# A change to a kernel

A Trainium2 kernel in raw Bass. Each change is traced through the code before it is run; then its result is given, and at the end why.

## The inputs

From the reference program:

~~~python
kernel_name = 'mk_cond_seq_d1_seqx_r4_96e6b1'
~~~

The reference program's inputs, by name, type and shape:

~~~text
x: float32 [8, 512, 256]
cond_1024: float32 [8, 256]
L0_cond_Wc: float32 [256, 1536]
L0_cond_bc: float32 [1536]
L0_cond_Wq: float32 [256, 256]
L0_cond_bq: float32 [256]
L0_cond_Wk: float32 [256, 256]
L0_cond_bk: float32 [256]
L0_cond_Wv: float32 [256, 256]
L0_cond_bv: float32 [256]
L0_cond_Wo: float32 [256, 256]
L0_cond_bo: float32 [256]
L0_cond_W1: float32 [256, 1024]
L0_cond_b1: float32 [1024]
L0_cond_W2: float32 [1024, 256]
L0_cond_b2: float32 [256]
~~~

## The kernel

This version passes the check below. Parts that the changes do not touch are left out, as marked.

~~~python
from contextlib import ExitStack
import concourse.bass as bass
from concourse import mybir
F32 = mybir.dt.float32
F32R = mybir.dt.float32r
BF16 = mybir.dt.bfloat16
ALU = mybir.AluOpType
ACT = mybir.ActivationFunctionType
AXX = mybir.AxisListType.X
NB, S, H = 8, 512, 256
NH, DH = 16, 16
MLP = 4 * H
P = 128
KC = H // P
TT = S // P
JT = MLP // P
QPARTS = (0, 0, 1, 1, 0, 2)
KPARTS = (0, 1, 0, 1, 2, 0)
NSLOT = len(QPARTS)
MROW = NSLOT * DH
KROWS = MROW + 2
G = 4
NG = NH // G
STEPS = NG * TT
EPS = 1e-5
QK_BANKS = (4, 5, 2, 3)
C_BLOCKS = (1, 1) + (3,) * (STEPS - 3) + (4,)
TURN_BLOCKS, QK_BLOCKS, V_BLOCKS = (1, 1), (0, 1, 0, 1), (0, 1, 0, 1)
UP_BLOCKS, DOWN_BLOCKS = (1, 1, 1), (2, 2, 2, 2, 2, 0, 0, 0)
assert sum(map(sum, (C_BLOCKS, TURN_BLOCKS, QK_BLOCKS, V_BLOCKS, UP_BLOCKS, DOWN_BLOCKS))) == NH * TT
HALF, EXTRA = NH * TT // 2, 8
OLD_BLOCKS = (5, 5, 5, 5, 4) + (0,) * (STEPS - 5)
NEW_BLOCKS = (0,) * 5 + (3,) * 3 + (4,) * (STEPS - 8)
OLD_TURN = 4
assert HALF + EXTRA + sum(OLD_BLOCKS) == NH * TT and OLD_TURN < STEPS // 2
WO_AT, LN2_AT, TURN_AT = 2, 5, 5
HB, HR = 2, 3
SH1, SC1, G1, SH2, SC2, G2 = range(6)
def dit_block(nc, x, c, Wc, bc, Wq, bq, Wk, bk, Wv, bv, Wo, bo, W1, b1, W2, b2, out,
              c6_scr, parts_scr, y_scr, r_scr):
    with ExitStack() as ctx:
        def sb(name, shape, dt=F32):
            return ctx.enter_context(nc.sbuf_tensor(name, shape, dt))
        def sem(name):
            return ctx.enter_context(nc.semaphore(name))
        ps = ctx.enter_context(nc.psum_tensor("ps", [P, 8, 512], F32))
        wqkvo = [sb(f"wqkvo_{n}", [P, 4, KC, H], F32R) for n in ("hi", "lo")]
        w1 = [sb(f"w1_{n}", [P, KC, MLP], F32R) for n in ("hi", "lo")]
        w2 = [sb(f"w2_{n}", [P, JT, H], F32R) for n in ("hi", "lo")]
        bo_b = sb("bo_b", [P, H])
        b2_b = sb("b2_b", [P, H])
        bias_t = sb("bias_t", [P, 3 * KC + JT])
        bqk = bias_t[:, 0:2 * KC].rearrange("p (n c) -> p n c", n=2)
        bv_t = bias_t[:, 2 * KC:3 * KC]
        b1_t = bias_t[:, 3 * KC:]
        ident = sb("ident", [P, P])
        mhalf = sb("mhalf", [P, TT])
        warm = sb("warm", [P, 2])
        mod = sb("mod", [P, 12, NB])
        xa = sb("xa", [P, TT, H])
        xn = [xa, sb("xn2", [P, TT, H])]
        stats = [sb(f"stats{n}", [P, TT, 6]) for n in (1, 2)]
        mv = [sb(f"mv{n}", [P, TT, 2]) for n in (1, 2)]
        vare = [sb(f"vare{n}", [P, TT]) for n in (1, 2)]
        rstd = [sb(f"rstd{n}", [P, TT]) for n in (1, 2)]
        z1 = sb("z", [P, KC, S])
        z = [z1, z1]
        zh = [sb(f"zh{n}", [P, KC, S], F32R) for n in (1, 2)]
        zl = [sb(f"zl{n}", [P, KC, S], F32R) for n in (1, 2)]
        qst = [sb(f"qst{n}", [P, NH, S], BF16) for n in (0, 1)]
        kst = [sb(f"kst{n}", [P, NH, S], BF16) for n in (0, 1)]
        stage = qst[1][:].rearrange("p h s -> p (h s)").bitcast(F32).rearrange("p (n f) -> p n f", n=2)
        mlp_stage = kst[1][:].rearrange("p h s -> p (h s)").bitcast(F32)
        vaug = [sb(f"vaug{n}", [P, TT, NH, 2 * DH]) for n in (0, 1)]
        wc_half = [vaug[0][:].rearrange("p t h d -> p (t h d)")[:, 0:6 * H],
                   qst[0][:].rearrange("p h s -> p (h s)").bitcast(F32)[:, 0:6 * H]]
        mx = sb("mx", [P, TT, NH])
        mrow = sb("mrow", [NH, 2, S], BF16)
        prob = sb("prob", [P, 2, G, S])
        prob_flat = prob[:].rearrange("p n g s -> p (n g s)")
# ... lines 81 to 83 left out
        rb = sb("rb", [P, KC, S])
        den = rb[:, 0, 0:NH * S // P]
        rec = rb[:, 1, 0:NH * S // P]
        ysb = rb
        yh, yl = zh[0], zl[0]
# ... lines 89 to 120 left out
        v_done = sem("v_done")
        vaug_done = sem("vaug_done")
        s_done = sem("s_done")
        max_done = sem("max_done")
        mt_done = sem("mt_done")
        mrow_done = sem("mrow_done")
        m_loaded = sem("m_loaded")
        half_turned, half_rows, half_loaded = sem("half_turned"), sem("half_rows"), sem("half_loaded")
        st_done = sem("st_done")
        exp_done = sem("exp_done")
# ... lines 131 to 156 left out
        def schedule(step, engine):
            for i in (-2, -1, 0, 1):
                step(i, i % 2)
            with engine.Fori(2, 5, 2) as i:
                step(i, 0)
                step(i + 1, 1)
            for i in (6, 7, 8):
                step(i, i % 2)
        def runs(i, lag):
            return not isinstance(i, int) or 0 <= i + lag < NB
        def later(i, lag, n):
            return not isinstance(i, int) or i + lag >= n
        def final(b):
            return isinstance(b, int) and b == NB - 1
        def z_of(n, b):
            return rb if n == 1 and final(b) else z[n]
        def zh_of(n, b):
            return zh[0] if final(b) else zh[n]
        def zl_of(n, b):
            return zl[0] if final(b) else zl[n]
        def xn_of(n, b):
            return xd if n == 1 and final(b) else xn[n]
        def x1_of(b):
            return xa if final(b) else x1
        def c_blocks(i, s):
            return (OLD_BLOCKS[s], NEW_BLOCKS[s]) if isinstance(i, int) and i == 0 else (0, C_BLOCKS[s])
        def tail_blocks(i):
            new = NEW_BLOCKS if isinstance(i, int) and i == 0 else C_BLOCKS
            return NH * TT - sum(map(sum, (new, TURN_BLOCKS, QK_BLOCKS, V_BLOCKS)))
        def early(i):
            return isinstance(i, int) and i < 0
        block = ctx.enter_context(nc.Block())
        @block.sync
        def _(sp):
# ... lines 191 to 211 left out
            def step(i, par):
                if runs(i, 2) and later(i, 2, 1) and not early(i) or early(i) and not later(i, 2, 1):
                    b = i + 3 if early(i) else i + 2
                    sp.wait_ge(tp_done[0], b)
                    sp.dma_start(xa[:], x[bass.ds(b, 1)].rearrange("o (t p) f -> p (o t) f", p=P)).then_inc(xa_loaded, 16)
# ... lines 217 to 221 left out
                if runs(i, -1):
                    if later(i, -1, 1):
                        sp.wait_ge(o_gated, i - 1)
                    sp.dma_start(gm[:], c6_scr[bass.ds(i - 1, 1), G2 * H:(G2 + 1) * H].broadcast_to([P, H])).then_inc(gm_loaded, 16)
                def load_maxima(first, last, loaded):
                    for n in range(2):
                        sp.dma_start(qst[1 - par][MROW + n:MROW + n + 1, first:last, :],
                                     mrow[0:last - first, n, :]).then_inc(loaded, 16)
                if runs(i, 0) and not later(i, 0, 1):
                    sp.wait_ge(mrow_done, 2)
                    for n in range(2):
                        sp.dma_start(qst[par][MROW + n:MROW + n + 1, NH // 2:NH, :], mrow[0:NH // 2, n, :]).then_inc(m_loaded, 16)
                if runs(i, 0):
                    for g in range(NG):
                        sp.wait_ge(y_evac, NG * i + g + 1)
                        sp.dma_start(y_scr[G * g:G * (g + 1)].rearrange("h r s -> (h r) s"), ysb[:, g % 2, :]).then_inc(y_written[g % 2], 16)
                    for n in range(2):
                        sp.wait_ge(y_written[n], 32 * i + 32)
                    sp.dma_start(den, y_scr[:, DH, :].rearrange("h (a s) -> h a s", s=NH * S // P)).then_inc(den_loaded, 16)
                    sp.wait_ge(xg_done, i + 1)
                    for k in range(KC):
                        sp.dma_start(yc[:, k, :], y_scr[8 * k:8 * k + 8, 0:DH, :]).then_inc(yc_loaded, 16)
                def write_parts(b, j):
                    sp.wait_ge(part_l, 4 * b + j + 1)
                    m = j % 2
                    sp.dma_start(parts_scr[j // 2, :, m * P:(m + 1) * P, :].rearrange("n p s -> p n s"),
                                 parts[:, j, :, :]).then_inc(parts_written[j // 2], 16)
                def load_stack(b, w):
                    sp.wait_ge(parts_written[w], 32 * b + 32)
                    for slot in range(NSLOT):
                        stk, which = (qst, QPARTS) if w == 0 else (kst, KPARTS)
                        sp.dma_start(stk[par][slot * DH:(slot + 1) * DH, :, :],
                                     parts_scr[w, which[slot]].rearrange("(h d) s -> d h s", d=DH)).then_inc(stack_loaded, 16)
                if early(i) and later(i, 2, 1):
                    sp.wait_ge(c6_written, 16)
                    sp.wait_ge(prep_pe, 4)
                    sp.wait_ge(w_split, 4)
                    sp.wait_ge(const_set, 6)
                if runs(i, 2):
                    write_parts(i + 2, 0)
                    write_parts(i + 2, 1)
                    if early(i):
                        load_stack(i + 2, 0)
                if runs(i, 0):
                    sp.wait_ge(rec_done, i + 1)
                    sp.dma_start(r_scr.rearrange("h (a s) -> (h a) s", s=NH * S // P), rec).then_inc(r_written, 16)
                if runs(i, 2):
                    write_parts(i + 2, 2)
# ... lines 270 to 274 left out
                if runs(i, 2):
                    if not early(i):
                        load_stack(i + 2, 0)
                    load_stack(i + 2, 1)
                if early(i) and runs(i, 1):
                    sp.wait_ge(half_rows, 2)
                    load_maxima(0, NH // 2, half_loaded)
                elif runs(i, 1):
                    sp.wait_ge(mrow_done, 2 * i + 4)
                    load_maxima(0, NH, m_loaded)
                if runs(i, -1):
                    sp.wait_ge(o_done, i)
# ... lines 287 to 290 left out
        def _(pool):
            pool.memset(ident[:], 0.0).then_inc(ident_set, 1)
            pool.wait_ge(ident_set, 1)
            pool.affine_select(out=ident[:], in_=ident[:], compare_op=ALU.not_equal, fill=1.0, base=0,
                               pattern=[[-1, P]], channel_multiplier=1).then_inc(ident_set, 1)
            pool.memset(warm[:], 0.0).then_inc(warm_set, 1)
# ... lines 297 to 302 left out
            def mlp_weights():
                pool.wait_ge(w_split, 4)
                pool.tensor_tensor(w1[1][:].rearrange("p c f -> p (c f)"), mlp_stage[:, 0:2048],
                                   w1[0][:].rearrange("p c f -> p (c f)").bitcast(F32), ALU.subtract).then_inc(const_set, 1)
                pool.tensor_tensor(w2[1][:].rearrange("p c f -> p (c f)"), mlp_stage[:, 2048:4096],
                                   w2[0][:].rearrange("p c f -> p (c f)").bitcast(F32), ALU.subtract).then_inc(const_set, 1)
                pool.wait_ge(const_set, 6)
                pool.memset(kst[1][MROW:KROWS, :, :], -1.0).then_inc(const_set, 1)
            def norm(n, b):
                pool.wait_ge(stat_done[n], 3 * b + 3)
                pool.tensor_tensor(rstd[n][:], vare[n][:], mhalf[:], ALU.pow).then_inc(rstd_done[n], 1)
            def z_lo(n, b):
                pool.wait_ge(zh_done[n], 2 * b + 2)
                pool.tensor_tensor(zl[n][:], z[n][:], zh[n][:].bitcast(F32), ALU.subtract).then_inc(zl_done[n], 1)
            def step(i, par):
                if runs(i, -1) and not final(i - 1):
                    norm(1, i - 1)
                if runs(i, 2):
                    norm(0, i + 2)
                if early(i) and not later(i, 2, 1):
                    pool.wait_ge(prep_pe, 2)
                    pool.memset(vaug[0][:, :, :, DH:], 1.0).then_inc(const_set, 1)
                def add_b2():
                    pool.wait_ge(gm_loaded, 16 * i)
                    pool.wait_ge(yh_done, i)
                    pool.wait_ge(yl_done, i)
                    pool.tensor_tensor(gbias, gm[:], b2_b[:], ALU.mult).then_inc(gb2_done, 1)
                    pool.wait_ge(gb2_done, i)
                    pool.wait_ge(xn_done[1], i)
                    pool.tensor_tensor(x1_of(i - 1)[:], x1_of(i - 1)[:], gbias.unsqueeze(1).broadcast_to([P, TT, H]),
                                       ALU.add).then_inc(x1g_done, 1)
                if runs(i, -1) and not final(i - 1):
                    add_b2()
                if runs(i, 0):
                    pool.wait_ge(ga_loaded, 16 * i + 16)
                    if later(i, 0, 1):
                        pool.wait_ge(x1g_done, i)
                    pool.tensor_tensor(gbias, ga[:], bo_b[:], ALU.mult).then_inc(gbo_done, 1)
                    pool.wait_ge(gbo_done, i + 1)
                    pool.wait_ge(xd_loaded, 16 * i + 16)
                    pool.tensor_tensor(xd[:], xd[:], gbias.unsqueeze(1).broadcast_to([P, TT, H]), ALU.add).then_inc(xg_done, 1)
                if runs(i, 2):
                    b = i + 2
                    for j in range(4):
                        if j == 2 and runs(i, -1):
                            z_lo(1, i - 1)
                        pool.wait_ge(part_m, 4 * b + j + 1)
                        pool.tensor_tensor(parts[:, j, 2, :], rest[:, j % 2, :], parts[:, j, 1, :], ALU.subtract).then_inc(part_l, 1)
                    if early(i) and later(i, 2, 1):
                        mlp_weights()
                if runs(i, -1):
                    b = i - 1
                    for j in range(JT):
                        pool.wait_ge(hh_done, JT * b + j + 1)
                        pool.tensor_tensor(hl[:, j % HR, :], hb[:, j % HB, :], hh[:, j % HR, :].bitcast(F32), ALU.subtract).then_inc(hl_done, 1)
                        if final(i) and j == LN2_AT:
                            norm(1, i)
                        if final(b) and j == JT // 2:
                            add_b2()
            schedule(step, pool)
        @block.scalar
        def _(act):
# ... lines 365 to 367 left out
            def load_table(func):
                act.activation(warm[:, 1:2], warm[:, 0:1], func)
# ... lines 370 to 384 left out
            def evacuate_y(b, g):
                act.wait_ge(pv_done, STEPS * b + TT * g + TT)
                if g >= 2:
                    act.wait_ge(y_written[g % 2], 32 * b + 16)
                elif later(b, 0, 1):
                    act.wait_ge(yn_done, b)
                act.activation(ysb[:, g % 2, :], ps[:, 4 + g % 2, :], ACT.Copy).then_inc(y_evac, 1)
            def step(i, par):
                if runs(i, 0):
                    for w in range(2):
                        act.wait_ge(parts_written[w], 32 * (i + 2) if runs(i, 1) else 32 * NB)
                    for s in range(STEPS):
                        for p in range(2):
                            act.wait_ge(st_done, 32 * i + 2 * s + p + 1)
                            if s >= 2:
                                act.wait_ge(pv_done, STEPS * i + s - 1)
                            elif later(i, 0, 1):
                                act.wait_ge(pv_done, STEPS * i)
                            act.activation(prob[:, s % 2, 2 * p:2 * p + 2, :], ps[:, 2 * p:2 * p + 2, :], ACT.Exp,
                                           scale=1.0 / DH).then_inc(exp_done, 1)
                        if s >= 5 and s % TT == 1:
                            evacuate_y(i, s // TT - 1)
                if runs(i, 2):
                    if not later(i, 2, 1):
                        act.wait_ge(prep_dve, 7)
                    modulate(0, i + 2, 2, SH1, SC1)
                if runs(i, 0):
                    evacuate_y(i, NG - 1)
                if runs(i, -1) and not final(i - 1):
                    modulate(1, i - 1, 0, SH2, SC2)
                if runs(i, 2):
                    b = i + 2
                    for j in range(4):
                        act.wait_ge(qk_done, 4 * b + j + 1)
                        if j % 2 == 0 and later(i, 2, 1) and not runs(i, 0):
                            act.wait_ge(parts_written[j // 2], 32 * b)
                        act.activation(parts[:, j, 0, :], ps[:, QK_BANKS[j], :], ACT.Identity,
                                       bias=bqk[:, j // 2, j % 2:j % 2 + 1]).then_inc(part_h, 1)
                    for n in range(2):
                        act.wait_ge(v_done, 2 * b + n + 1)
                        act.activation(vaug[par][:, 2 * n:2 * n + 2, :, 0:DH],
                                       ps[:, 4 + n, :].rearrange("p (t h d) -> p t h d", t=2, d=DH), ACT.Copy).then_inc(vaug_done, 1)
                if early(i) and not later(i, 2, 1):
                    act.wait_ge(wmlp_loaded, 64)
                    act.activation(w1[0][:].rearrange("p c f -> p (c f)"), mlp_stage[:, 0:2048], ACT.Copy).then_inc(w_split, 1)
                    act.activation(w2[0][:].rearrange("p c f -> p (c f)"), mlp_stage[:, 2048:4096], ACT.Copy).then_inc(w_split, 1)
                if runs(i, -1):
                    b = i - 1
                    if not final(b):
                        load_table(ACT.Gelu)
                    for j in range(JT):
                        act.wait_ge(w1_done, JT * b + j + 1)
                        if j >= HB or final(b):
                            act.wait_ge(hl_done, JT * b + j - HB + 1)
                        else:
                            act.wait_ge(zl_done[1], i)
                        act.activation(hb[:, j % HB, :], ps[:, 4 + j % 2, :], ACT.Gelu, bias=b1_t[:, j:j + 1]).then_inc(gelu_done, 1)
                    if runs(i, 1):
                        load_table(ACT.Exp)
                    if final(i):
                        modulate(1, i, 6, SH2, SC2)
            schedule(step, act)
        @block.tensor
        def _(pe):
            def three(out_, ah, al, bh, bl, start, stop=True):
                for n, (a, b) in enumerate(((ah, bh), (ah, bl), (al, bh))):
                    m = pe.matmul(out_, a, b, start=start and n == 0, stop=stop and n == 2, skip_group_check=True)
                return m
            pe.wait_ge(ident_set, 2)
            pe.wait_ge(c_loaded, 16)
            for k in range(KC):
                m = pe.transpose(ps[:, 0, k * NB:(k + 1) * NB], stage[0:NB, 1, k * P:(k + 1) * P], ident[0:NB, 0:NB])
            m.then_inc(prep_pe, 1)
            pe.wait_ge(prep_dve, 3)
            pe.wait_ge(wc_loaded, 16 * KC)
            for n in range(3):
                for k in range(KC):
                    m = pe.matmul(ps[0:NB, 1 + n, :], z[0][:, 1, k * NB:(k + 1) * NB], wc_half[k][:, n * 512:(n + 1) * 512],
                                  start=k == 0, stop=k == KC - 1)
            m.then_inc(prep_pe, 1)
            pe.wait_ge(prep_dve, 4)
            for n in range(12):
                m = pe.transpose(ps[:, 4, n * NB:(n + 1) * NB], stage[0:NB, 1, 256 + n * P:256 + (n + 1) * P], ident[0:NB, 0:NB])
            m.then_inc(prep_pe, 1)
            pe.wait_ge(bias_loaded, 64)
            nb = 3 * KC + JT
            pe.transpose(ps[:, 5, 0:nb], stage[0:nb, 1, 1792:1920], ident[0:nb, 0:nb]).then_inc(prep_pe, 1)
            def transposes(n, b, bank):
                pe.wait_ge(xn_done[n], b + 1)
                for k in range(KC):
                    for t in range(TT):
                        m = pe.transpose(ps[:, bank + k, t * P:(t + 1) * P], xn_of(n, b)[:, t, k * P:(k + 1) * P], ident[:])
                m.then_inc(tp_done[n], 1)
            block_at = [0]
            def scores(i, par, blocks, banks=(6, 7)):
                for _ in range(blocks if runs(i, 1) else 0):
                    n = block_at[0]
                    block_at[0] = (n + 1) % (NH * TT)
                    h, t = n // TT, n % TT
                    if n >= len(banks):
                        pe.wait_ge(max_done, 64 * (i + 1) + n - len(banks) + 1)
                        if early(i) and n == HALF:
                            pe.wait_ge(half_rows, 2)
                    elif n == 0:
                        pe.wait_ge(stack_loaded, 192 * (i + 2))
                        if later(i, 1, 1):
                            pe.wait_ge(mrow_done, 2 * (i + 1))
                    pe.matmul(ps[:, banks[n % len(banks)], :], qst[1 - par][0:MROW, h, t * P:(t + 1) * P], kst[1 - par][0:MROW, h, :],
                              start=True, stop=True).then_inc(s_done, 1)
            def turn_maxima(i, first=0, last=NH, turned=mt_done):
                if runs(i, 1):
                    pe.wait_ge(max_done, 64 * (i + 1) + TT * last)
                    for t in range(TT):
                        m = pe.transpose(ps[0:last - first, 6, t * P:(t + 1) * P], mx[:, t, first:last], ident[:])
                    m.then_inc(turned, 1)
            def pv(b, par, s):
                g, kt = s // TT, s % TT
                pe.wait_ge(exp_done, 32 * b + 2 * s + 2)
                if kt == 0:
                    if g >= 2:
                        pe.wait_ge(y_evac, NG * b + g - 1)
                    elif later(b, 0, 1):
                        pe.wait_ge(x1_gated, b)
                for q in range(G):
                    m = pe.matmul(ps[32 * q:32 * q + 32, 4 + g % 2, :], vaug[par][:, kt, G * g + q, :], prob[:, s % 2, q, :],
                                  start=kt == 0, stop=kt == TT - 1, skip_group_check=True)
                m.then_inc(pv_done, 1)
            def transposed_scores(b, par, s, p):
                g, kt = s // TT, s % TT
                for q in (2 * p, 2 * p + 1):
                    m = pe.matmul(ps[:, q, :], kst[par][0:KROWS, G * g + q, kt * P:(kt + 1) * P],
                                  qst[par][0:KROWS, G * g + q, :], start=True, stop=True)
                m.then_inc(st_done, 1)
            def first_transposed(b, par):
                if later(b, 0, 1):
                    pe.wait_ge(m_loaded, 32 * (b + 1))
                else:
                    pe.wait_ge(half_loaded, 32)
                pe.wait_ge(part_l, 4 * (b + 2) if runs(b, 1) else 4 * NB)
                if later(b, 0, 2):
                    pe.wait_ge(o_gated, b - 1)
                for p in range(2):
                    transposed_scores(b, par, 0, p)
            def step(i, par):
                has_b, has_c, has_a, has_mlp = runs(i, 1), runs(i, 0), runs(i, 2), runs(i, -1)
                others = (lambda n: 0) if early(i) else (lambda n: n)
                if has_c:
                    if not later(i, 0, 1):
                        pe.wait_ge(const_set, 7)
                        first_transposed(i, par)
                    pe.wait_ge(vaug_done, 2 * (i + 2) if has_b else 2 * NB)
                    for s in range(STEPS):
                        old, new = c_blocks(i, s)
                        def between(first, last):
                            scores(i - 1, 1 - par, min(last, old) - first)
                            scores(i, par, min(last, old + new) - max(first, old))
                        if s == STEPS // 2 and not later(i, 0, 1):
                            pe.wait_ge(m_loaded, 32)
                        for p in range(2):
                            if s:
                                pe.wait_ge(exp_done, 32 * i + 2 * s - 1 + p)
                                transposed_scores(i, par, s, p)
                            between(p, p + 1)
                        if s:
                            pv(i, par, s - 1)
                        between(2, old + new)
                        if s == OLD_TURN and not later(i, 0, 1):
                            turn_maxima(i - 1, NH // 2, NH)
                    pe.wait_ge(exp_done, 32 * (i + 1))
                if has_a:
                    if later(i, 2, 1) and not has_c:
                        pe.wait_ge(rest_done, 4 * (i + 2))
                    transposes(0, i + 2, 2)
                if has_c:
                    pv(i, par, STEPS - 1)
                scores(i, par, others(TURN_BLOCKS[0]))
                if has_mlp and not final(i - 1):
                    transposes(1, i - 1, 0)
                scores(i, par, others(TURN_BLOCKS[1]))
                if has_a:
                    b = i + 2
                    if not later(i, 2, 1):
                        pe.wait_ge(w_split, 2)
                        pe.wait_ge(prep_dve, 7)
                    for w in range(2):
                        for m in range(2):
                            if w == 0 and has_c:
                                pe.wait_ge(y_evac, NG * (i + 1) + m - 1)
                            for k in range(KC):
                                if w == 0 and m == 0:
                                    pe.wait_ge(zh_done[0], 2 * b + k + 1)
                                for n in range(2):
                                    pe.matmul(ps[:, QK_BANKS[2 * w + m], :], wqkvo[n][:, w, k, m * P:(m + 1) * P], zh[0][:, k, :],
                                              start=k == 0 and n == 0, stop=False)
                        pe.wait_ge(zl_done[0], b + 1)
                        for m in range(2):
                            for k in range(KC):
                                last = pe.matmul(ps[:, QK_BANKS[2 * w + m], :], wqkvo[0][:, w, k, m * P:(m + 1) * P], zl[0][:, k, :],
                                                 start=False, stop=k == KC - 1)
                            last.then_inc(qk_done, 1)
                            scores(i, par, others(QK_BLOCKS[2 * w + m]))
                    for t in range(TT):
                        if t % 2 == 0:
# ... lines 588 to 592 left out
                        if t % 2:
                            m.then_inc(v_done, 1)
                        scores(i, par, others(V_BLOCKS[t]))
                else:
                    scores(i, par, others(sum(QK_BLOCKS + V_BLOCKS)))
                def wo_products(bank):
                    pe.wait_ge(yh_done, i + 1)
                    for t in range(TT):
                        f = slice(t * P, (t + 1) * P)
                        for k in range(KC):
                            for n in range(2):
                                pe.matmul(ps[:, bank + t // 2, (t % 2) * H:(t % 2 + 1) * H], yh[:, k, f], wqkvo[n][:, 3, k, :],
                                          start=k == 0 and n == 0 and t % 2 == 0, stop=False, skip_group_check=True)
                    if not final(i):
                        first_transposed(i + 1, 1 - par)
                    pe.wait_ge(yl_done, i + 1)
                    for t in range(TT):
                        f = slice(t * P, (t + 1) * P)
                        for k in range(KC):
                            m = pe.matmul(ps[:, bank + t // 2, (t % 2) * H:(t % 2 + 1) * H], yl[:, k, f], wqkvo[0][:, 3, k, :],
                                          start=False, stop=k == KC - 1, skip_group_check=True)
                        if t % 2:
                            m.then_inc(wo_done, 1)
                if has_mlp:
                    b = i - 1
                    def up(j):
                        if j >= 2:
                            pe.wait_ge(gelu_done, JT * b + j - 1)
                        else:
                            if j == 0:
                                pe.wait_ge(zh_done[1], 2 * i)
                            if final(b):
                                pe.wait_ge(gelu_done, JT * b)
                            elif has_a:
                                pe.wait_ge(vaug_done, 2 * (i + 3) + j - 1)
                            else:
                                pe.wait_ge(y_evac, NG * (i + 1) + j - 1)
                        f = slice(j * P, (j + 1) * P)
                        for k in range(KC):
                            for n in range(2):
                                pe.matmul(ps[:, 4 + j % 2, :], w1[n][:, k, f], zh_of(1, b)[:, k, :], start=k == 0 and n == 0, stop=False)
                        if j == 0:
                            pe.wait_ge(zl_done[1], i)
                        for k in range(KC):
                            m = pe.matmul(ps[:, 4 + j % 2, :], w1[0][:, k, f], zl_of(1, b)[:, k, :], start=False, stop=k == KC - 1)
                        m.then_inc(w1_done, 1)
                    def down(j):
                        pe.wait_ge(hl_done, JT * b + j + 1)
                        if j == 0:
                            pe.wait_ge(rest_done, 4 * (i + 3) if has_a else 4 * NB)
                            if final(b):
                                pe.wait_ge(o_gated, b)
                        for t in range(TT):
                            f = slice(t * P, (t + 1) * P)
                            m = three(ps[:, t, 0:H], hh[:, j % HR, f], hl[:, j % HR, f], w2[0][:, j, :], w2[1][:, j, :],
                                      j == 0, j == JT - 1)
                        m.then_inc(w2_done, 1)
                    for j in range(3):
                        up(j)
                        scores(i, par, UP_BLOCKS[j])
                    for j in range(JT):
                        down(j)
                        scores(i, par, DOWN_BLOCKS[j])
                        if j == 5:
                            turn_maxima(i)
                        if j + 3 < JT:
                            up(j + 3)
                        if final(i) and j == WO_AT:
                            wo_products(6)
                        if final(i) and j == TURN_AT:
                            pe.wait_ge(x1_gated, NB)
                            transposes(1, i, 6)
                elif early(i):
                    scores(i, par, HALF, (6, 7, 0, 1))
                    turn_maxima(i, 0, NH // 2, half_turned)
                    scores(i, par, EXTRA)
                else:
                    scores(i, par, tail_blocks(i))
                    turn_maxima(i)
                if has_c and not final(i):
                    if has_mlp:
                        pe.wait_ge(gelu_done, JT * i)
                    elif has_a:
                        pe.wait_ge(vaug_done, 2 * (i + 3))
                    wo_products(4)
            schedule(step, pe)
        @block.vector
        def _(dve):
            dve.wait_ge(prep_act, 1)
            e = z[0][:, 0, 0:KC * NB]
            dve.tensor_scalar(e, e, 1.0, None, ALU.add).then_inc(prep_dve, 1)
            dve.wait_ge(prep_dve, 1)
            dve.reciprocal(z[0][:, 0, 64:64 + KC * NB], e).then_inc(prep_dve, 1)
            dve.wait_ge(prep_dve, 2)
            dve.tensor_tensor(z[0][:, 1, 0:KC * NB], ps[:, 0, 0:KC * NB], z[0][:, 0, 64:64 + KC * NB], ALU.mult).then_inc(prep_dve, 1)
            def statistics(n, b, src, t):
                if t == 0:
                    if later(b, 0, 1):
                        dve.wait_ge(xn_done[n], b)
                    if n == 1:
                        dve.wait_ge(x1_done, b + 1)
                    else:
                        dve.wait_ge(xa_loaded, 16 * (b + 1))
                m = dve.bn_stats(stats[n][:, t, :], src[:, t, :])
                if t == TT - 1:
                    m.then_inc(stat_done[n], 1)
            def variance(n, b):
                dve.wait_ge(stat_done[n], 3 * b + 1)
                dve.memset(vare[n][:], EPS)
                for t in range(TT):
                    m = dve.bn_aggr(mv[n][:, t, :], stats[n][:, t, :])
                m.then_inc(stat_done[n], 1)
                dve.wait_ge(stat_done[n], 3 * b + 2)
                dve.tensor_tensor(vare[n][:], mv[n][:, :, 1], vare[n][:], ALU.add).then_inc(stat_done[n], 1)
            def normalise(n, b, src, t):
                if t == 0:
                    dve.wait_ge(rstd_done[n], b + 1)
                    if n == 1 and later(b, 0, 1) and not final(b):
                        dve.wait_ge(out_written, 16 * b)
                    dve.wait_ge(stat_done[n], 3 * b + 3)
                m = dve.tensor_scalar(xn_of(n, b)[:, t, :], src[:, t, :], mv[n][:, t, 0:1], rstd[n][:, t:t + 1],
                                      ALU.subtract, ALU.mult)
                if t == TT - 1:
                    m.then_inc(xn_done[n], 1)
            def norm_piece(n, b, src, k):
                if k < TT:
                    statistics(n, b, src, k)
                elif k == TT:
                    variance(n, b)
                elif k > TT:
                    normalise(n, b, src, k - TT - 1)
# ... lines 724 to 730 left out
            for t in range(TT):
                normalise(0, 0, xa, t)
            dve.wait_ge(prep_pe, 3)
            dve.tensor_copy(mod[:].rearrange("p n b -> p (n b)"), ps[:, 4, 0:12 * NB]).then_inc(prep_dve, 1)
            dve.wait_ge(prep_dve, 5)
            for n in (SC1, SC2):
                m = dve.tensor_scalar(mod[:, 2 * n:2 * n + 2, :], mod[:, 2 * n:2 * n + 2, :], 1.0, None, ALU.add)
            m.then_inc(prep_dve, 1)
            dve.wait_ge(wqkvo_loaded, 64)
            dve.tensor_copy(wqkvo[0][:].rearrange("p n c f -> p (n c f)"), stage[:, 0, :]).then_inc(w_split, 1)
            dve.wait_ge(w_split, 1)
            dve.tensor_tensor(wqkvo[1][:].rearrange("p n c f -> p (n c f)"), stage[:, 0, :],
                              wqkvo[0][:].rearrange("p n c f -> p (n c f)").bitcast(F32), ALU.subtract).then_inc(w_split, 1)
            dve.wait_ge(prep_pe, 4)
            dve.tensor_copy(bias_t[:], ps[:, 5, 0:3 * KC + JT]).then_inc(prep_dve, 1)
            dve.wait_ge(prep_dve, 7)
            block_at = [0]
            def row_max(i, blocks, banks=(6, 7)):
                if not runs(i, 1):
                    return
                for _ in range(blocks):
                    n = block_at[0]
                    block_at[0] = (n + 1) % (NH * TT)
                    if n == 0 and later(i, 1, 1):
                        dve.wait_ge(mt_done, i + 1)
                    dve.wait_ge(s_done, 64 * (i + 1) + n + 1)
                    h, t = n // TT, n % TT
                    dve.tensor_reduce(mx[:, t, h:h + 1], ps[:, banks[n % len(banks)], :], AXX, ALU.max).then_inc(max_done, 1)
            def z_hi(n, b):
                for k in range(KC):
                    dve.wait_ge(z_done[n], 2 * b + k + 1)
                    dve.tensor_copy(zh_of(n, b)[:, k, :], z_of(n, b)[:, k, :]).then_inc(zh_done[n], 1)
            def z_lo(n, b):
                dve.wait_ge(zh_done[n], 2 * (b + 1))
                dve.tensor_tensor(zl_of(n, b)[:], z_of(n, b)[:], zh_of(n, b)[:].bitcast(F32), ALU.subtract).then_inc(zl_done[n], 1)
            def maxima_rows(i, heads=NH, turned=mt_done, done=mrow_done):
                if not runs(i, 1):
                    return
                if turned is mt_done:
                    dve.wait_ge(mt_done, i + 2)
                    if later(i, 1, 1):
                        dve.wait_ge(m_loaded, 32 * (i + 1))
                    else:
                        dve.wait_ge(half_loaded, 32)
                else:
                    dve.wait_ge(turned, 1)
                dve.tensor_copy(mrow[0:heads, 0, :], ps[0:heads, 6, :]).then_inc(done, 1)
                dve.wait_ge(done, 2 * (i + 1) + 1)
                dve.tensor_tensor(mrow[0:heads, 1, :], ps[0:heads, 6, :], mrow[0:heads, 0, :], ALU.subtract).then_inc(done, 1)
            def step(i, par):
                has_b, has_c, has_a, has_mlp = runs(i, 1), runs(i, 0), runs(i, 2), runs(i, -1)
                others = (lambda n: 0) if early(i) else (lambda n: n)
                ln2 = {2: (0, 1), 3: (2, 3), 4: (4,), 7: (5, 6), 8: (7, 8)}
                ln1 = {5: (0, 1), 6: (2, 3), 9: (4,), 12: (5, 6), 13: (7, 8)}
                for s in range(STEPS):
                    old, new = c_blocks(i, s)
                    for n in range(max(4, old)):
                        if has_c and n < old:
                            row_max(i - 1, 1)
                        elif has_c and n < old + new:
                            row_max(i, 1)
                        if n < 2:
                            if has_mlp and not final(i - 1):
                                for k in ln2.get(s, ())[n:n + 1]:
                                    norm_piece(1, i - 1, x1, k)
                            if has_a and later(i, 2, 1):
                                for k in ln1.get(s, ())[n:n + 1]:
                                    norm_piece(0, i + 2, xa, k)
                    if s == OLD_TURN and has_c and not later(i, 0, 1):
                        maxima_rows(i - 1, NH // 2)
                row_max(i, others(TURN_BLOCKS[0]))
                if has_a:
                    z_hi(0, i + 2)
                    z_lo(0, i + 2)
                row_max(i, others(TURN_BLOCKS[1]))
                if has_mlp and not final(i - 1):
                    z_hi(1, i - 1)
                    if not has_a:
                        z_lo(1, i - 1)
                def rest_of(b, j):
                    dve.wait_ge(part_h, 4 * b + j + 1)
                    if j >= 2:
                        dve.wait_ge(part_l, 4 * b + j - 1)
                    dve.scalar_tensor_tensor(out=rest[:, j % 2, :], in0=ps[:, QK_BANKS[j], :], scalar=bqk[:, j // 2, j % 2:j % 2 + 1],
                                             in1=parts[:, j, 0, :], op0=ALU.add, op1=ALU.subtract).then_inc(rest_done, 1)
                    dve.wait_ge(rest_done, 4 * b + j + 1)
                    dve.tensor_copy(parts[:, j, 1, :], rest[:, j % 2, :]).then_inc(part_m, 1)
                for j in range(4):
                    if j == 3:
                        row_max(i, others(QK_BLOCKS[3] + sum(V_BLOCKS[0:2])))
                    if has_a:
                        rest_of(i + 2, j)
# ... lines 823 to 825 left out
                    if j < 3:
                        row_max(i, others(QK_BLOCKS[j]))
                row_max(i, others(sum(V_BLOCKS[2:4])))
                def y_norm(part):
                    if part == 0:
# ... lines 831 to 833 left out
                    if part == 1:
                        dve.wait_ge(v_done, 2 * (i + 3) if has_a else 2 * NB)
                        dve.wait_ge(yn_done, i + 1)
                        for k in range(KC):
                            m = dve.tensor_scalar(yh[:, k, :], yc[:, k, :], bv_t[:, k:k + 1], None, ALU.add)
                        m.then_inc(yh_done, 1)
                    if part == 2:
                        dve.wait_ge(yh_done, i + 1)
                        for k in range(KC):
                            m = dve.scalar_tensor_tensor(out=yl[:, k, :], in0=yc[:, k, :], scalar=bv_t[:, k:k + 1],
                                                         in1=yh[:, k, :].bitcast(F32), op0=ALU.add, op1=ALU.subtract)
                        m.then_inc(yl_done, 1)
                def residual(wo_out):
                    dve.wait_ge(wo_done, 2 * (i + 1))
                    dve.wait_ge(xg_done, i + 1)
                    if later(i, 0, 1) and not final(i):
                        dve.wait_ge(o_done, i)
                    dve.tensor_tensor(x1_of(i)[:], wo_out.rearrange("p n (t f) -> p (n t) f", t=2),
                                      ga[:].unsqueeze(1).broadcast_to([P, TT, H]), ALU.mult).then_inc(x1_gated, 1)
                    dve.wait_ge(x1_gated, i + 1)
                    dve.tensor_tensor(x1_of(i)[:], x1_of(i)[:], xd[:], ALU.add).then_inc(x1_done, 1)
                if has_mlp:
                    b = i - 1
                    row_max(i, UP_BLOCKS[0])
                    for j in range(JT):
                        dve.wait_ge(gelu_done, JT * b + j + 1)
                        if j >= HR:
                            dve.wait_ge(w2_done, JT * b + j - HR + 1)
                        elif later(i, -1, 1):
                            dve.wait_ge(w2_done, JT * b)
                        dve.tensor_copy(hh[:, j % HR, :], hb[:, j % HB, :]).then_inc(hh_done, 1)
                        if j + 1 < len(UP_BLOCKS):
                            row_max(i, UP_BLOCKS[j + 1])
                        elif j >= 2:
                            row_max(i, DOWN_BLOCKS[j - 2])
                        if j == JT - 1:
                            maxima_rows(i)
                        if j >= 5 and has_c and not final(i):
                            y_norm(j - 5)
                        if final(i) and j == WO_AT:
                            for part in range(3):
                                y_norm(part)
                        if final(i) and j == LN2_AT:
                            residual(ps[:, 6:8, :])
                            for t in range(TT):
                                statistics(1, i, xa, t)
                            variance(1, i)
                        if final(i) and j == LN2_AT + 1:
                            for t in range(TT):
                                normalise(1, i, xa, t)
                        if final(i) and j == JT - 1:
                            z_hi(1, i)
                            z_lo(1, i)
                    dve.wait_ge(w2_done, JT * i)
                    dve.tensor_tensor(osb[:], ps[:, 0:TT, 0:H], gm[:].unsqueeze(1).broadcast_to([P, TT, H]), ALU.mult).then_inc(o_gated, 1)
                    dve.wait_ge(o_gated, i)
                    dve.wait_ge(x1g_done, i)
                    dve.tensor_tensor(osb[:], osb[:], x1_of(b)[:], ALU.add).then_inc(o_done, 1)
                else:
                    if early(i):
                        row_max(i, HALF, (6, 7, 0, 1))
                        maxima_rows(i, NH // 2, half_turned, half_rows)
                        row_max(i, EXTRA)
                    else:
                        row_max(i, tail_blocks(i))
                        maxima_rows(i)
                    if has_c:
                        for part in range(3):
                            y_norm(part)
                if has_c and not final(i):
                    residual(ps[:, 4:6, :])
            schedule(step, dve)
_INS = ["x", "cond_1024"] + ["L0_cond_" + n for n in ("Wc", "bc", "Wq", "bq", "Wk", "bk", "Wv", "bv", "Wo", "bo", "W1", "b1", "W2", "b2")]
def kernel(**inputs):
    import numpy as _np
    import concourse.bacc as _bacc
    from concourse import mybir as _mybir
    from concourse.bass_utils import run_bass_kernel_spmd as _run
    nc = _bacc.Bacc("TRN2", target_bir_lowering=False, num_devices=1)
    arrays, args = {}, []
    for name in _INS:
        a = _np.ascontiguousarray(inputs[name])
        arrays[f"in_{name}_dram"] = a
        args.append(nc.dram_tensor(f"in_{name}_dram", a.shape, _mybir.dt.from_np(a.dtype), kind="ExternalInput").ap())
    args.append(nc.dram_tensor("out_0_dram", (NB, S, H), _mybir.dt.float32, kind="ExternalOutput").ap())
    args.append(nc.dram_tensor("c6_scratch", (NB, 6 * H), _mybir.dt.float32).ap())
    args.append(nc.dram_tensor("parts_scratch", (2, 3, H, S), _mybir.dt.bfloat16).ap())
    args.append(nc.dram_tensor("y_scratch", (NH, 2 * DH, S), _mybir.dt.float32).ap())
    args.append(nc.dram_tensor("r_scratch", (NH, S), _mybir.dt.float32).ap())
    dit_block(nc, *args)
    r = _run(nc, [arrays], core_ids=[0])
    return r.results[0]["out_0_dram"]
~~~

## The check

Each version is built for the chip and then run in the instruction-level simulator with its race detector on. The run must end, and the outputs must be finite and agree with the reference within bounds. A version can fail by a data race, a semaphore race, a deadlock, NaN or inf, wrong values, a read of memory that it has not written, or a refusal by the build. The simulator fills memory that was never written with NaN and refuses most reads of bytes that still belong to an earlier tile.

## Change 1, to the kernel above

~~~diff
--- before.py
+++ after.py
@@ -28,10 +28,10 @@
 TURN_BLOCKS, QK_BLOCKS, V_BLOCKS = (1, 1), (0, 1, 0, 1), (0, 1, 0, 1)
 UP_BLOCKS, DOWN_BLOCKS = (1, 1, 1), (2, 2, 2, 2, 2, 0, 0, 0)
 assert sum(map(sum, (C_BLOCKS, TURN_BLOCKS, QK_BLOCKS, V_BLOCKS, UP_BLOCKS, DOWN_BLOCKS))) == NH * TT
-HALF, EXTRA = NH * TT // 2, 8
-OLD_BLOCKS = (5, 5, 5, 5, 4) + (0,) * (STEPS - 5)
-NEW_BLOCKS = (0,) * 5 + (3,) * 3 + (4,) * (STEPS - 8)
-OLD_TURN = 4
+HALF, EXTRA = NH * TT // 2, 14
+OLD_BLOCKS = (5, 5, 4, 4) + (0,) * (STEPS - 4)
+NEW_BLOCKS = (0,) * 4 + (4,) * (STEPS - 4)
+OLD_TURN = 3
 assert HALF + EXTRA + sum(OLD_BLOCKS) == NH * TT and OLD_TURN < STEPS // 2
 WO_AT, LN2_AT, TURN_AT = 2, 5, 5
 HB, HR = 2, 3
@@ -483,19 +483,17 @@
                     h, t = n // TT, n % TT
                     if n >= len(banks):
                         pe.wait_ge(max_done, 64 * (i + 1) + n - len(banks) + 1)
-                        if early(i) and n == HALF:
-                            pe.wait_ge(half_rows, 2)
                     elif n == 0:
                         pe.wait_ge(stack_loaded, 192 * (i + 2))
                         if later(i, 1, 1):
                             pe.wait_ge(mrow_done, 2 * (i + 1))
                     pe.matmul(ps[:, banks[n % len(banks)], :], qst[1 - par][0:MROW, h, t * P:(t + 1) * P], kst[1 - par][0:MROW, h, :],
                               start=True, stop=True).then_inc(s_done, 1)
-            def turn_maxima(i, first=0, last=NH, turned=mt_done):
+            def turn_maxima(i, first=0, last=NH, turned=mt_done, bank=6):
                 if runs(i, 1):
                     pe.wait_ge(max_done, 64 * (i + 1) + TT * last)
                     for t in range(TT):
-                        m = pe.transpose(ps[0:last - first, 6, t * P:(t + 1) * P], mx[:, t, first:last], ident[:])
+                        m = pe.transpose(ps[0:last - first, bank, t * P:(t + 1) * P], mx[:, t, first:last], ident[:])
                     m.then_inc(turned, 1)
             def pv(b, par, s):
                 g, kt = s // TT, s % TT
@@ -544,10 +542,10 @@
                             if s:
                                 pe.wait_ge(exp_done, 32 * i + 2 * s - 1 + p)
                                 transposed_scores(i, par, s, p)
-                            between(p, p + 1)
+                            between(*((p, p + 1) if later(i, 0, 1) else (p, 2 * p + 1)))
                         if s:
                             pv(i, par, s - 1)
-                        between(2, old + new)
+                        between(2 if later(i, 0, 1) else 3, old + new)
                         if s == OLD_TURN and not later(i, 0, 1):
                             turn_maxima(i - 1, NH // 2, NH)
                     pe.wait_ge(exp_done, 32 * (i + 1))
@@ -663,9 +661,10 @@
                             pe.wait_ge(x1_gated, NB)
                             transposes(1, i, 6)
                 elif early(i):
-                    scores(i, par, HALF, (6, 7, 0, 1))
-                    turn_maxima(i, 0, NH // 2, half_turned)
-                    scores(i, par, EXTRA)
+                    scores(i, par, HALF + 2, (6, 7, 0, 1))
+                    pe.wait_ge(vaug_done, 4)
+                    turn_maxima(i, 0, NH // 2, half_turned, 4)
+                    scores(i, par, EXTRA - 2)
                 else:
                     scores(i, par, tail_blocks(i))
                     turn_maxima(i)
@@ -763,7 +762,7 @@
             def z_lo(n, b):
                 dve.wait_ge(zh_done[n], 2 * (b + 1))
                 dve.tensor_tensor(zl_of(n, b)[:], z_of(n, b)[:], zh_of(n, b)[:].bitcast(F32), ALU.subtract).then_inc(zl_done[n], 1)
-            def maxima_rows(i, heads=NH, turned=mt_done, done=mrow_done):
+            def maxima_rows(i, heads=NH, turned=mt_done, done=mrow_done, bank=6):
                 if not runs(i, 1):
                     return
                 if turned is mt_done:
@@ -774,9 +773,9 @@
                         dve.wait_ge(half_loaded, 32)
                 else:
                     dve.wait_ge(turned, 1)
-                dve.tensor_copy(mrow[0:heads, 0, :], ps[0:heads, 6, :]).then_inc(done, 1)
+                dve.tensor_copy(mrow[0:heads, 0, :], ps[0:heads, bank, :]).then_inc(done, 1)
                 dve.wait_ge(done, 2 * (i + 1) + 1)
-                dve.tensor_tensor(mrow[0:heads, 1, :], ps[0:heads, 6, :], mrow[0:heads, 0, :], ALU.subtract).then_inc(done, 1)
+                dve.tensor_tensor(mrow[0:heads, 1, :], ps[0:heads, bank, :], mrow[0:heads, 0, :], ALU.subtract).then_inc(done, 1)
             def step(i, par):
                 has_b, has_c, has_a, has_mlp = runs(i, 1), runs(i, 0), runs(i, 2), runs(i, -1)
                 others = (lambda n: 0) if early(i) else (lambda n: n)
@@ -891,9 +890,9 @@
                     dve.tensor_tensor(osb[:], osb[:], x1_of(b)[:], ALU.add).then_inc(o_done, 1)
                 else:
                     if early(i):
-                        row_max(i, HALF, (6, 7, 0, 1))
-                        maxima_rows(i, NH // 2, half_turned, half_rows)
-                        row_max(i, EXTRA)
+                        row_max(i, HALF + 2, (6, 7, 0, 1))
+                        maxima_rows(i, NH // 2, half_turned, half_rows, 4)
+                        row_max(i, EXTRA - 2)
                     else:
                         row_max(i, tail_blocks(i))
                         maxima_rows(i)
~~~

### Trace

1. The hunks, in order.
 - Constants: EXTRA 8→14, OLD_BLOCKS sums to 18, NEW_BLOCKS to 48, OLD_TURN 4→3.
 - `scores` loses the `half_rows` wait at n == HALF. `turn_maxima` gains `bank=6`, the PSUM bank that it writes.
 - `between` in the tensor step takes (0,1), (1,3), (3,…) for i = 0.
 - PE early branch: 34 scores on banks 6,7,0,1, then `pe.wait_ge(vaug_done, 4)`, a turn into bank 4, and 12 scores on banks 6,7.
 - `maxima_rows` gains `bank`, which both of its reads use.
 - DVE early branch: row_max 34, maxima_rows from bank 4, row_max 12.

2. Counts. HALF + EXTRA + sum(OLD) = 32 + 14 + 18 = 64, and OLD_TURN = 3 < 8, so the assertion holds. PE and DVE each issue 34 + 12 = 46 in the early branch. `tail_blocks(0)` = 64 − 48 − 2 − 2 − 2 = 10 on both engines. These agree.

3. Does the new `between` split issue the same number as DVE consumes at i = 0?
 - s = 0, old 5, new 0: old pieces are 1, min(3,5)−1 = 2, and 5−3 = 2, total 5. New pieces are −4, −2 and 0, so `range` is empty for each.
 - s = 2, old 4: 1, 2, 1, total 4.
 - s = 4 and s = 15, old 0, new 4: old pieces 0, −1, −3; new pieces 1, 2, 1, total 4.
 DVE runs `range(max(4, old))`, giving 5, 5, 4, 4 old and then 4 new per step. For i ≥ 1, and in the Fori where `later` returns True, the arguments are as before. The counts match.

4. Score banks at i = −1.
 - n = 32 goes to bank 6 under max_done ≥ 29, so n = 28 has been read. n = 33 goes to bank 7 under max_done ≥ 30, so n = 29 has been read.
 - After the switch to two banks, n = 34 goes to bank 6 under max_done ≥ 33, which covers the read of n = 32. n = 35 goes to bank 7 under ≥ 34, which covers n = 33. n = 45 goes to bank 7 under ≥ 44, which covers n = 43.
 - Banks 0 and 1 last held n = 30 and 31. The turn's max_done ≥ 32 precedes `first_transposed`, which writes them next.
 No reuse comes too early.

5. Could DVE's maxima for n = 32, 33 collide with the half transposes, which may now run concurrently? They write mx[:, 0, 8] and mx[:, 1, 8]. The transposes read mx[:, t, 0:8]. The bytes are disjoint, and max_done ≥ 32 covers every column read.

6. Does removing the `half_rows` wait expose the turned rows? They now sit in bank 4, while the scores use 6 and 7. The next printed PE write of bank 4 is pv(0) at s = 1 of step 0. Before it, `first_transposed` waits `half_loaded` ≥ 32. SP issues those DMAs only after `sp.wait_ge(half_rows, 2)`, which both DVE reads of bank 4 have raised. The removed wait is covered by that chain.

7. Is bank 4 free when the turn writes it at i = −1? The block's V products are read from banks 4 and 5 by ACT, and each read raises `vaug_done`: two for b = 0 and two for b = 1. So 4 means that both V reads of block 1 are complete. The Trainium skill's PSUM page says that different engines on one bank and quadrant collide, so a completion wait of this sort is needed. For step −1, the value 4 is right. Lines 588 to 592, which start the V products, are left out; DVE's earlier reads of bank 4 in `rest_of` are not decided here.

8. Is that wait reached only at i = −1? The schedule calls `step` for −2, −1, 0, 1. `early(i)` is `isinstance(i, int) and i < 0`, which holds for −2 as well.
 At i = −2, has_mlp = runs(−2, −1) tests 0 ≤ −3 and is False, so PE enters `elif early(i):`.
 - `scores(-2, par, 34, …)`: runs(−2, 1) tests 0 ≤ −1, False, so it issues nothing.
 - `pe.wait_ge(vaug_done, 4)` has no such guard and is issued.
 - `turn_maxima` is guarded by `if runs(i, 1)` and issues nothing.
 So PE waits for 4 at the end of step −2.

9. Can `vaug_done` reach 4 there? The printed increments are in ACT's step: `act.wait_ge(v_done, 2 * b + n + 1)` and then `.then_inc(vaug_done, 1)`, for n = 0, 1 with b = i + 2.
 - Step −2, b = 0: waits v_done 1 and 2, raised by PE's V products at t = 1 and t = 3 of its own step −2, before the new wait. This takes vaug_done to 2.
 - Step −1, b = 1: the increments to 3 and 4 need v_done 3 and 4. PE raises these in `has_a` of step −1, which is behind the wait in PE's program.
 The Pool memset of vaug's ones raises `const_set`, not `vaug_done`. No printed line raises it elsewhere; `modulate` is left out, but its printed calls concern z.
 ACT therefore waits for PE's v_done, while PE waits for ACT's vaug_done. ACT cannot even get that far: its `qk_done` waits for b = 1 start at 5, also raised by PE in step −1. The cycle is closed.

10. Do other engines release it? DVE at i = −2 has `row_max` and `maxima_rows` both returning on `not runs(i, 1)`, and moves to step −1. There it depends on ACT's products, which need PE transposes of block 1. Neither SP nor Pool writes vaug_done. Nothing breaks the cycle.

11. Second turn at s = 3: all 64 old scores have been issued, max_done ≥ 64 holds, and bank 6 is free. New block n = 0 waits `mrow_done` ≥ 2, raised after DVE has read bank 6. This part closes, though the run would not get there.

12. Weighing: the counts, bank reuse and turned rows hold. The unguarded `pe.wait_ge(vaug_done, 4)` in step −2 asks for 4 when only 2 can come before PE's next step. It happens on every schedule and precedes any other effect of the change. The forecast is a deadlock.

Verdict before the run: it deadlocks (chance of passing: 3 in 100).

### Result

The version deadlocked.

~~~text
DeadlockException: Deadlock detected!
simulate(): machine quiescent with 21 timeline(s) still parked — deadlock:
  core 0 I-2307: parked on SemWait { wait: SyncWait { sync_type: semaphore, id: 141, ant_name: Some("vaug_done"), wait_mode: sem_ge_imm, wait_value: Some(4), wait_reg: None }, receive_overhead_ns: 12 }
  core 0 I-551: parked on SemWait { wait: SyncWait { sync_type: semaphore, id: 135, ant_name: Some("part_m"), wait_mode: sem_ge_imm, wait_value: Some(5), wait_reg: None }, receive_overhead_ns: 35 }
  core 0 I-6308: parked on SemWait { wait: SyncWait { sync_type: semaphore, id: 126, ant_name: Some("z_done1"), wait_mode: sem_ge_imm, wait_value: Some(3), wait_reg: None }, receive_overhead_ns: 7 }
[cut]
~~~

## Trying a fix

Steps 8 to 10 found it: the parked `vaug_done` wait for 4 is PE's unguarded line in step −2. Pool's `part_m` 5 and DVE's `z_done1` 3 belong to block 1, behind it; the list is cut. The wait needs the `runs(i, 1)` guard its neighbours have.

~~~diff
--- before.py
+++ after.py
@@ -663,5 +663,6 @@
                 elif early(i):
                     scores(i, par, HALF + 2, (6, 7, 0, 1))
-                    pe.wait_ge(vaug_done, 4)
+                    if runs(i, 1):
+                        pe.wait_ge(vaug_done, 4)
                     turn_maxima(i, 0, NH // 2, half_turned, 4)
                     scores(i, par, EXTRA - 2)
~~~

At i = −2 PE now passes straight to step −1, where its V products for block 1 let ACT raise `vaug_done` to 4 before the half turn. The risk is what the deadlock hid: bank 4's earlier reads, which rest on left-out lines, and the new order of turns in step 0. The printed chains through `half_loaded`, `mt_done` and `mrow_done` close, so a pass is likely. Chance of passing: 88 in 100.

The patched version passed the check.

The run confirms the guard: it cures the deadlock at its source, and the change keeps its new counts and bank 4 turn. The patched version was not run on a chip. No run tested a single hunk alone, so none is proven by itself. In step −1 the wait stands as the change placed it, and nothing is given up. Placing `z_done1` at block 1 rests partly on its left-out definition; `z_hi(0, 1)` fits it.

## Why change 1 failed

A semaphore wait stands in its engine's program order, so its count must be reachable without that engine's later instructions. The Trainium skill's page "Trainium Architecture — The Big Picture" says that each engine has its own instruction stream and that engines synchronize only through semaphores. Before the change the early branch was safe at i = −2: it held only calls that return or issue nothing when `runs(i, 1)` is false. The same program would likely hang a chip, since no printed line outside ACT's step raises that semaphore.

The trace in hindsight. Steps 8 and 9 decided it, and the run of the patched version bears them out. Recounts hold: 32 + 14 + 18 = 64, 34 + 12 = 46, 64 − 48 − 6 = 10.

Step 7 left DVE's `rest_of` reads of bank 4 undecided, and the section on the fix took that bank's earlier reads to rest on left-out lines, but printed lines order them before the half turn. `rest_of` first waits `part_h`, which ACT's read of the same bank raises. In step −1 DVE runs `rest_of` and waits for its `rest_done` before its first `row_max`, and the half turn waits `max_done` ≥ 32.

Step 7's value 4 is safe but more than bank 4 alone needs: ACT's read of that bank for block 1 raises the count to 3, and the read of bank 5 raises it to 4. Steps 3 to 6 and 11 are consistent with the pass, which settles nothing about a chip.

To carry over. When a bare wait is added to a branch that several schedule steps share, evaluate it at each step that enters the branch, and check that its value can be reached before that engine's later instructions; guards inside neighbouring helpers do not cover it.
